# A change to a kernel

A Trainium2 kernel in raw Bass. Each change is traced through the code before it is run; then its result is given, and at the end why.

## The inputs

From the reference program:

~~~python
kernel_name = 'mk_xattn_ffn_d1_seqx_r8_0ee34e'
~~~

The reference program's inputs, by name, type and shape:

~~~text
x: float32 [16, 256, 128]
ctx_1024: float32 [16, 64, 128]
mask_1x1xSxS2_if1: int32 [1, 1, 256, 64]
L0_xattn_Wq: float32 [128, 128]
L0_xattn_Wk: float32 [128, 128]
L0_xattn_Wv: float32 [128, 128]
L0_xattn_Wo: float32 [128, 128]
L0_ffn_centroids: float32 [8, 128]
L0_ffn_routing_bias: float32 [8]
L0_ffn_Wfc_r: float32 [8, 512, 128]
L0_ffn_Wproj_r: float32 [8, 128, 512]
L0_ffn_Wfc_sh: float32 [2, 512, 128]
L0_ffn_Wproj_sh: float32 [2, 128, 512]
~~~

## The kernel

This version passes the check below. Parts that the changes do not touch are left out, as marked.

~~~python
import numpy as np
from contextlib import ExitStack
import concourse.bass as bass
from concourse import mybir
F32 = mybir.dt.float32
F16 = mybir.dt.float16
I32 = mybir.dt.int32
BF16 = mybir.dt.bfloat16
ALU = mybir.AluOpType
ACT = mybir.ActivationFunctionType
AX_X = mybir.AxisListType.X
AX_XY = mybir.AxisListType.XY
P = 128
D = 128
B, S, SK = 16, 256, 64
H, DK = 16, 8
HH = H // 2
PAIRS = B // 2
TILES = B * S // P
TP = TILES // PAIRS
UNITS = 2 * PAIRS
EXPERTS, SHARED = 8, 2
NE = EXPERTS + SHARED
F = 4 * D
FC = F // P
EPS = 1e-5
W_SCALE = 64.0
REGION = B * S + 2 * P
GT = 2 * P
MAX_TILES = (2 * B * S + EXPERTS * (GT - 1)) // GT
ROW = 2 * D + 2
NG = 8
ROUNDS, REST = divmod(MAX_TILES, NG)
QUAD = 4
GRP = 32
# ... lines 36 to 41 stand in the diff
QT = TILES // QUARTERS
WEIGHT_PARTS = ((0, 4), (4, 6), (6, NE), (SHARED, 6), (6, NE))
WEIGHT_UNITS = ((), ((3, 0),), ((3, 1),), ((3, 2),), ((3, 3),), ((4, 0),), ((4, 1),), ((4, 2), (4, 3)))
LN2_STEPS = 5
QUARTER = 4
BASICS, BUILT = 6, 22
SKIP = 1 << 20
NBANK = 8
BANK = 512
def xattn_moe_kernel(nc, x, ctx_t, wq_t, wk_t, wv_t, wo_t, cent_t, rbias, wfc_t, wproj_t, out, gathered, results):
    with ExitStack() as stack:
        def sb(name, shape, dt=F32):
            return stack.enter_context(nc.sbuf_tensor(name, shape, dt))
        def sem(name):
            return stack.enter_context(nc.semaphore(name))
        X = sb("X", [P, PAIRS, 2, 2, D])
        wo = sb("wo", [P, 2, 2, D])
        cent = sb("cent", [P, EXPERTS])
        centH = sb("centH", [P, EXPERTS], F16)
        centL = sb("centL", [P, EXPERTS], F16)
        bias8 = sb("bias8", [P, EXPERTS])
        ident = sb("ident", [P, P])
        negI = sb("negI", [P, P], BF16)
        eps = sb("eps", [P, 1])
        zero = sb("zero", [P, 1])
        tables = sb("tables", [P, 2])
        V = sb("V", [P, PAIRS, D])
        kRep = sb("kRep", [P, PAIRS, HH, SK], F16)
        spare = sb("spare", [P, 2 * ROW + 2 * 12 * TILES], F16)
        vPad = [sb(f"vPad{j}", [P, 2, HH * (GRP + DK)]) for j in range(2)]
        qRep = sb("qRep", [P, PAIRS, HH, S], F16)
        xn = sb("xn", [P, 2, TP, D])
        mv = sb("mv", [P, TILES, 2])
        sd = sb("sd", [P, TILES])
        rstd = sb("rstd", [P, TILES])
        shift = sb("shift", [P, TILES])
        stats = sb("stats", [P, 2 * TP, 6])
        mv2 = sb("mv2", [P, 2 * TP, 2])
        var2 = sb("var2", [P, 2 * TP])
        newton = sb("newton", [P, 2 * TP])
        rstd2 = sb("rstd2", [P, 2 * TP])
        rstd2p1 = sb("rstd2p1", [P, 2 * TP])
        half_var, neg_mean = sb("half_var", [P, 2 * TP]), sb("neg_mean", [P, 2 * TP])
        shift2 = sb("shift2", [P, 2 * TP])
        consts = sb("consts", [P, 3, 2 * TP])
        xs = sb("xs", [P, TILES, ROW], F16)
        Mx = sb("Mx", [P, 2, P], BF16)
        Z = sb("Z", [P, 2, P])
        rZ = sb("rZ", [P, 2, P])
        E = sb("E", [P, 4, HH, P, 2])
        oT = sb("oT", [P, 2, 2, P])
        x2 = sb("x2", [P, 2, TILES * P], F16)
        wfcH = sb("wfcH", [P, NE, F], F16)
        wfcL = sb("wfcL", [P, NE, F], F16)
        wprojH = sb("wprojH", [P, NE, FC * D], F16)
        wprojL = sb("wprojL", [P, NE, FC * D], F16)
        gate = sb("gate", [P, 2, TILES])
        ident16 = sb("ident16", [P, P], F16)
        before = sb("before", [P, P], BF16)
        ones16 = sb("ones16", [P, P], BF16)
        member = sb("member", [P, EXPERTS, TILES], BF16)
        newrow = sb("newrow", [P, EXPERTS, TILES])
        region = sb("region", [P, EXPERTS, TILES])
        tile_no = sb("tile_no", [P, MAX_TILES, EXPERTS])
        slot = sb("slot", [P, 2, TILES], I32)
        token = sb("token", [P, 2, TILES], I32)
        counts = sb("counts", [P, EXPERTS], I32)
        tiles_of = sb("tiles_of", [P, EXPERTS], I32)
        table = sb("table", [P, 2, -(-MAX_TILES // QUAD) * QUAD], I32)
        padding = spare[:, 0:2 * ROW].rearrange("p (s r) -> p s r", s=2)
        x2_flat = x2[:].rearrange("p l t -> p (l t)")
        x2_rest = x2_flat[:, B * S:].bitcast(F32)
        ctxT = x2_rest[:, 0:B * SK].rearrange("p (a b s) -> p a b s", a=PAIRS, b=2)
        xnT = x2_rest[:, B * SK:B * SK + 2 * TP * P].rearrange("p (j t) -> p j t", j=2)
        q_flat = qRep[:].rearrange("p a g q -> p (a g q)")
        xg = q_flat[:, 0:NG * 2 * ROW].rearrange("p (k s r) -> p k s r", k=NG, s=2)
        xgT = q_flat[:, NG * 2 * ROW:NG * 2 * ROW + 4 * GT].rearrange("p (k l q) -> p k l q", k=2, l=2)
        yk = q_flat.bitcast(F32).rearrange("p (a k t d) -> p a k t d", a=PAIRS, k=2, t=TP)
        E_flat = E[:].rearrange("p a g q o -> p (a g q o)")
        yg = E_flat[:, 0:NG * 2 * D].rearrange("p (k s d) -> p k s d", k=NG, s=2)
        NR = 12
        rt = E_flat[:, 0:NR * TILES * EXPERTS].rearrange("p (n t e) -> p n t e", n=NR, t=TILES)
        hid = sb("hid", [P, FC, BANK])
        q_rows = nc.dram_tensor("q_rows", (PAIRS, 2, P, 2 * S), F16, kind="Internal").ap()
        hidH, hidL = (E_flat[:, 4096 + 2048 * l:6144 + 2048 * l].bitcast(F16).rearrange(
            "p (j c n) -> p j c n", j=2, c=FC) for l in (0, 1))
        r1 = spare[:, 2 * ROW:2 * ROW + 2 * 12 * TILES].bitcast(F32).rearrange("p (n t) -> p n t", n=12)
        stats1 = Z[:].rearrange("p k q -> p (k q)")[:, 0:TILES * 6].rearrange("p (t s) -> p t s", s=6)
        xs_flat = xs[:].rearrange("p t r -> p (t r)")
        wqP = xs_flat[:, 0:2 * D].bitcast(F32)
        wq, wk, wv = (xs_flat[:, 4 * D + 2 * D * i:6 * D + 2 * D * i].bitcast(F32)
                      for i in range(3))
        row_of = [q_flat[:, a * HH * S:(a + 1) * HH * S] for a in range(PAIRS)]
        ks = row_of[4].rearrange("p (l h n) -> p l h n", l=2, h=2)
        qs = row_of[7].rearrange("p (j l n) -> p j l n", j=2, l=2)
        gH, gL = (x.rearrange("p j c n -> p j (c n)")[:, :, 0:FC * GT].rearrange("p j (c n) -> p j c n", c=FC)
                  for x in (hidH, hidL))
        select = row_of[5][:, 0:2 * QUARTER * P].rearrange("p (l g m) -> p l g m", l=2, g=QUARTER)
        raw_w = [E_flat[:, 6144:8192].rearrange("p (e n) -> p e n", n=F),
                 row_of[6].bitcast(F32).rearrange("p (e n) -> p e n", n=F),
                 hid[:],
                 xs_flat[:, 10 * D:10 * D + 4 * 2 * F].bitcast(F32).rearrange("p (e n) -> p e n", n=F),
                 x2_flat[:, 0:4 * 2 * F].bitcast(F32).rearrange("p (e n) -> p e n", n=F)]
        high_w, low_w = ([w[:, lo:hi] for w, (lo, hi) in zip(ws, WEIGHT_PARTS)] for ws in (
            (wfcH, wfcH, wfcH, wprojH, wprojH), (wfcL, wfcL, wfcL, wprojL, wprojL)))
        wproj_shared = [w[:, 0:SHARED].rearrange("p e n -> p (e n)").bitcast(F32) for w in (wprojH, wprojL)]
        hidden = [hid[:], q_flat[:, 12288:16384].bitcast(F32).rearrange("p (c n) -> p c n", c=FC)]
        sharedH, sharedL = (q_flat[:, at:at + 1024].rearrange("p (e n) -> p e n", e=SHARED) for at in (8192, 9216))
        iota8 = sb("iota8", [P, EXPERTS])
        banks = stack.enter_context(nc.psum_tensor("banks", [P, NBANK, BANK], F32))
        k_ps = [banks[:, i, :] for i in (0, 1)]
        v_ps = [banks[:, i, :] for i in (0, 1)]
        spread_ps = [[banks[:, 2 * i:2 * i + 2, :] for i in sides] for sides in ((1, 3), (0, 1))]
        t_ps = [banks[:, i, :] for i in (4, 5)]
        q_ps = [banks[:, i, :] for i in (6, 7)]
        t_in = t_ps + (PAIRS - 2) * [banks[:, 6, :]]
        q_in = q_ps + (PAIRS - 2) * [banks[:, 7, :]]
# ... lines 159 to 164 stand in the diff
                           for i in (0, 1))
        up_ps = [banks[:, i, :] for i in (0, 1, 2, 3)]
        dn_ps = [banks[:, i, :] for i in (4, 5)]
        g_ps = [banks[:, i, 0:BANK // 2].bitcast(F16).rearrange("p (l q) -> p l q", l=2) for i in (6, 7)]
        ctx_loaded, wq_loaded, wo_loaded = sem("ctx_loaded"), sem("wq_loaded"), sem("wo_loaded")
        x_loaded = [sem(f"x_loaded{q}") for q in range(4)]
        weights_loaded, small_loaded = [sem(f"weights_loaded{i}") for i in range(5)], sem("small_loaded")
        masks, shared_loaded = sem("masks"), sem("shared_loaded")
        k_ready, v_ready = sem("k_ready"), sem("v_ready")
        khi_ready, klo_ready, V_ready = sem("khi_ready"), sem("klo_ready"), sem("V_ready")
        select_ready, wqP_ready, inv_step = sem("select_ready"), sem("wqP_ready"), sem("inv_step")
        spread, spread_out = ([sem(f"{n}{i}") for i in range(2)] for n in ("spread", "spread_out"))
        q_stored = [sem(f"q_stored{j}") for j in range(2)]
        q_loaded = [sem(f"q_loaded{a}") for a in range(PAIRS)]
        qhi_ready, qlo_ready = sem("qhi_ready"), sem("qlo_ready")
        high_ready, low_ready = ([sem(f"{n}_ready{i}") for i in range(5)] for n in ("high", "low"))
        weight_scaled, raw_scaled = sem("weight_scaled"), [sem(f"raw_scaled{i}") for i in (3, 4)]
        ln_step = sem("ln_step")
        mv_ready, sd_ready, rstd_ready = sem("mv_ready"), sem("sd_ready"), sem("rstd_ready")
        xn_ready, xn1_ready, t_ready, xnT_ready, q_ready = (
            sem(n) for n in ("xn_ready", "xn1_ready", "t_ready", "xnT_ready", "q_ready"))
        vPad_ready = sem("vPad_ready")
        raw_ready, max_ready, s_ready = sem("raw_ready"), sem("max_ready"), sem("s_ready")
        exp_done, z_ready, rz_ready, attn_ready = (
            sem(n) for n in ("exp_done", "z_ready", "rz_ready", "attn_ready"))
        o_ready, oT_ready, y_ready, x_added = (sem(n) for n in ("o_ready", "oT_ready", "y_ready", "x_added"))
        xn2_ready, x2_added, t2_ready, hi_ready, lo_ready, x2_ready = (
            sem(n) for n in ("xn2_ready", "x2_added", "t2_ready", "hi_ready", "lo_ready", "x2_ready"))
        ln2_step, seed_ready, newton_step, rstd2_ready = (
            sem(n) for n in ("ln2_step", "seed_ready", "newton_step", "rstd2_ready"))
        route_ready, rstep, rneed, rexp = (sem(n) for n in ("route_ready", "rstep", "rneed", "rexp"))
        up_ready, h_ready, dn_ready, acc_done = (
            sem(n) for n in ("up_ready", "h_ready", "dn_ready", "acc_done"))
        late_ready, late_added = sem("late_ready"), sem("late_added")
# ... lines 199 to 204 stand in the diff
        padding_ready, padded = sem("padding_ready"), sem("padded")
        xg_loaded = [sem(f"xg_loaded{i}") for i in range(NG)]
        gT_ready, xgT_ready, gup_ready, gh_ready, gdn_ready, yg_ready = (
            sem(n) for n in ("gT_ready", "xgT_ready", "gup_ready", "gh_ready", "gdn_ready", "yg_ready"))
        yg_stored = [sem(f"yg_stored{i}") for i in range(NG)]
        yk_loaded = [sem(f"yk_loaded{i}") for i in range(PAIRS)]
        own_waits = sem("own_waits")
        gate_ready, gated = sem("gate_ready"), sem("gated")
        combined, combined_half = sem("combined"), sem("combined_half")
        stored = sem("stored")
        block = stack.enter_context(nc.Block())
        @block.sync
        def _(sp):
            sp.dma_start(ctxT, ctx_t).then_inc(ctx_loaded, 16)
            sp.dma_start(wk, wk_t).then_inc(ctx_loaded, 16)
            sp.dma_start(wv, wv_t).then_inc(ctx_loaded, 16)
            xv = x.rearrange("(q t p c) d -> q p t (c d)", q=4, p=P, c=2)
            Xv = X[:].rearrange("p (q a) b c d -> p q (a b) (c d)", q=4)
            for q in range(4):
                sp.dma_start(Xv[:, q], xv[q]).then_inc(x_loaded[q], 16)
                if q == 0:
                    sp.dma_start(wq, wq_t).then_inc(wq_loaded, 16)
            def load_weights(i):
                lo, hi = WEIGHT_PARTS[i]
                sp.dma_start(raw_w[i], (wfc_t, wproj_t)[i // 3][:, lo:hi]).then_inc(weights_loaded[i], 16)
            for part in range(3):
                load_weights(part)
            ov = out.rearrange("(a b p c) d -> p a b (c d)", a=PAIRS, p=P, c=2)
            Xo = X[:].rearrange("p a b c d -> p a b (c d)")
            sp.wait_ge(masks, BASICS)
            for b in range(2):
                for half in range(2):
                    for j in range(NGRP):
                        sp.dma_start(wo[GRP * j + 2 * DK * b:GRP * j + 2 * DK * (b + 1), b, half, :],
                                     wo_t[64 * half + 2 * DK * j:64 * half + 2 * DK * (j + 1), :]).then_inc(wo_loaded, 16)
            def store_q(n, j):
                sp.wait_ge(qlo_ready, 2 * n + j + 1)
                sp.dma_start(q_rows[2 * n + j].rearrange("l p n -> p l n"), qs[:, j]).then_inc(q_stored[j], 16)
            def load_q(n, j):
                pair = 2 * n + j
                sp.wait_ge(q_stored[j], 16 * n + 16)
                if pair == 6:
                    sp.wait_ge(low_ready[1], 2)
                if pair == 7:
                    sp.wait_ge(q_stored[0], 16 * n + 16)
                for l in range(2):
                    src = q_rows[pair, l].rearrange("(r g) n -> r (g n)", g=QUARTER)
                    for i in range(2):
                        sp.dma_start(qRep[2 * i + l:P:4, pair].rearrange("p g q -> p (g q)"), src
                                     ).then_inc(q_loaded[pair], 16)
            sp.dma_start(cent[:], cent_t).then_inc(small_loaded, 16)
            sp.dma_start(bias8[:], rbias).then_inc(small_loaded, 16)
            for j in range(2):
                store_q(0, j)
            for j in range(2):
                load_q(0, j)
            for part in range(3, 5):
                load_weights(part)
            for e in range(SHARED):
                sp.dma_start(wproj_shared[e], wproj_t[:, e]).then_inc(shared_loaded, 16)
            for n in range(1, PAIRS // 2):
                for j in range(2):
                    store_q(n, j)
# ... lines 268 to 301 left out
        def _(pool):
# ... lines 303 to 308 left out
            then(g.memset(ident[:], 0.0))
            then(g.affine_select(out=ident[:], in_=ident[:], compare_op=ALU.not_equal, fill=1.0, base=0,
# ... lines 311 to 358 left out
            def normalise(k, u):
                pool.wait_ge(rz_ready, u + 1)
                for half in range(2):
                    heads = E[:, k, half * HH // 2:half * HH // 2 + HH // 2]
                    g.tensor_tensor(heads, heads, rZ[:, k % 2, :].unsqueeze(1).unsqueeze(3).broadcast_to([P, HH // 2, P, 2]),
                                    ALU.mult).then_inc(attn_ready, 1)
            def inverse_deviation(n):
                pool.wait_ge(seed_ready, n + 1)
                y, z = rstd2[:], newton[:]
                ops = [(z, y, y, ALU.mult), (z, z, half_var[:], ALU.mult), (z, z, consts[:, 0], ALU.add),
                       (y, y, z, ALU.mult)] * 3
                ops += [(rstd2p1[:], y, consts[:, 1], ALU.add), (shift2[:], y, neg_mean[:], ALU.mult)]
# ... lines 371 to 399 left out
            pool.wait_ge(raw_ready, UNITS)
# ... lines 401 to 432 left out
        def _(act):
# ... lines 434 to 457 left out
            def spread_k_out(half):
                act.wait_ge(spread[0], half + 1)
                s.activation(kRep[:, :, half * QUARTER:half * QUARTER + 2].rearrange("p a g s -> p g a s"),
# ... lines 461 to 522 left out
            def exps(u, k, again):
                if again:
                    act.wait_ge(o_ready, u - 3)
                for i in range(2):
                    act.wait_ge(s_ready, 2 * u + i + 1)
                    s.activation(E[:, k, 4 * i:4 * i + 4].rearrange("p g q o -> p g o q"),
                                 scores[:, 2 * i:2 * i + 2].rearrange("p o (g q) -> p g o q", q=P), ACT.Exp,
                                 scale=DK ** -0.5).then_inc(exp_done, 1)
# ... lines 531 to 553 left out
            def four_units(n, first=False, second=False, third=False, last=False):
                for k in range(4):
# ... lines 556 to 565 left out
                    if first or second:
                        prologue_rest(u)
                    if k == 0 and not (first or second):
# ... lines 569 to 571 left out
                    if k > 1 and not (first or second):
# ... lines 573 to 575 left out
                    if k in (1, 2) and not (first or second):
# ... lines 577 to 579 left out
                if second:
                    act.wait_ge(low_ready[3], 4)
                if not (first or last):
                    second_norm(n - 1, 0, not second)
            four_units(0, first=True)
            four_units(1, second=True)
# ... lines 586 to 599 left out
            act.wait_ge(y_ready, UNITS - 3)
            copy_o(UNITS - 2, 0)
            sigmoid_exps(0)
            gelus(0, 0, False)
            act.wait_ge(y_ready, UNITS - 2)
            copy_o(UNITS - 1, 1)
# ... lines 606 to 674 left out
        def _(dve):
# ... lines 676 to 679 left out
            groups = ident[:].rearrange("p (b g x) -> p g b x", b=2, g=QUARTER)
# ... lines 681 to 699 left out
                dve.wait_ge(inv_step, i + 1)
                v.scalar_tensor_tensor(shift[:, tiles], mv[:, tiles, 0], -1.0, rstd[:, tiles], ALU.mult, ALU.mult
                                       ).then_inc(rstd_ready, 1)
            def first_norm():
                for i in range(TP):
                    last = v.tensor_scalar(xn[:, 0, i], X[:, 0, i // 2, i % 2, :], mv[:, i:i + 1, 0],
                                           rstd[:, i:i + 1], ALU.subtract, ALU.mult)
                last.then_inc(xn_ready, 1)
            def lows(part, lo, hi):
                for e in range(lo, hi):
                    dve.wait_ge(high_ready[part], e + 1)
                    v.scalar_tensor_tensor(low_w[part][:, e], raw_w[part][:, e], W_SCALE, high_w[part][:, e],
                                           ALU.mult, ALU.subtract).then_inc(low_ready[part], 1)
            def low_q(pair):
                dve.wait_ge(qhi_ready, pair + 1)
                v.tensor_tensor(qs[:, pair % 2, 1], q_in[pair], qs[:, pair % 2, 0], ALU.subtract).then_inc(qlo_ready, 1)
            def low_k(half):
                dve.wait_ge(khi_ready, half + 1)
                v.tensor_tensor(ks[:, 1, half], k_ps[half], ks[:, 0, half], ALU.subtract).then_inc(klo_ready, 1)
            def spread_k_out(half):
                dve.wait_ge(spread[1], half + 1)
                v.tensor_copy(kRep[:, :, half * QUARTER + 2:half * QUARTER + 4].rearrange("p a g s -> p g a s"),
                              spread_ps[half][1].rearrange("p g (a s) -> p g a s", s=SK)).then_inc(spread_out[1], 1)
            low_k(0)
            first_stats(0)
            low_k(1)
            inverse(0)
            first_norm()
            dve.wait_ge(wq_loaded, 16)
            v.tensor_copy(wqP.rearrange("p (h x g) -> p h x g", h=2, g=QUARTER),
                          wq.rearrange("p (h g x) -> p h x g", h=2, g=QUARTER)).then_inc(wqP_ready, 1)
            for half in range(2):
                spread_k_out(half)
            for pair in range(2):
                low_q(pair)
            first_stats(1)
            inverse(1)
            first_stats(2)
            first_stats(3)
            def pair_stats(n, j):
                step = LN2_STEPS * n + 2 * j
                own = range(j * TP, j * TP + TP)
                dve.wait_ge(x_added, 4 * n + 2 * j + 2)
                for i in own:
                    last = v.bn_stats(stats[:, i, :], X[:, 2 * n + j, i // 2 % 2, i % 2, :])
                last.then_inc(ln2_step, 1)
                dve.wait_ge(ln2_step, step + 1)
                dve.sem_inc(own_waits, 1)
                for i in own:
                    last = v.bn_aggr(mv2[:, i, :], stats[:, i, :])
                last.then_inc(ln2_step, 1)
            def deviation_seed(n, again):
                if again:
                    dve.wait_ge(xn2_ready, 2 * n)
                    dve.sem_inc(own_waits, 1)
                dve.wait_ge(ln2_step, LN2_STEPS * n + 4)
                v.tensor_scalar(var2[:], mv2[:, :, 1], EPS, None, ALU.add).then_inc(ln2_step, 1)
                dve.wait_ge(ln2_step, LN2_STEPS * n + 5)
                v.tensor_scalar(half_var[:], var2[:], -0.5, None, ALU.mult)
                v.tensor_scalar(neg_mean[:], mv2[:, :, 0], -1.0, None, ALU.mult)
                v.tensor_scalar(rstd2[:].bitcast(I32), var2[:].bitcast(I32), -0.5, float(0x5f3759df),
                                ALU.mult, ALU.add).then_inc(seed_ready, 1)
            def max_heads(u, k):
# ... lines 763 to 772 stand in the diff
                dve.wait_ge(y_ready, u + 1)
                v.tensor_tensor(X[:, pair, :, qh, :], X[:, pair, :, qh, :],
                                y_ps[:, 0:2 * D].rearrange("p (b d) -> p b d", b=2), ALU.add).then_inc(x_added, 1)
            def split_centroids():
                dve.wait_ge(small_loaded, 32)
                v.tensor_copy(centH[:], cent[:]).then_inc(rstep, 1)
                dve.wait_ge(rstep, 1)
                v.tensor_tensor(centL[:], cent[:], centH[:], ALU.subtract).then_inc(rstep, 1)
            def four_units(n, first, second):
                for k in range(4):
                    u = 4 * n + k
                    max_heads(u, k)
                    if first and k == 0:
                        inverse(2)
                        inverse(3)
                        lows(0, 0, 4)
                    if first and k == 1:
                        split_centroids()
                    if k == 3 and not first:
                        deviation_seed(n - 1, not second)
# ... lines 793 to 799 stand in the diff
                        add_attention(u - 3, (k + 1) % 2, 2 * n + (k - 3) // 2)
                    if k in (1, 2) and not first:
                        pair_stats(n - 1, k - 1)
            four_units(0, True, False)
            four_units(1, False, True)
# ... lines 805 to 811 stand in the diff
                                ).then_inc(late_ready, 1)
            def late_add(pair, j):
                xv = X[:, pair].rearrange("p b c d -> p (b c) d")
                v.tensor_tensor(xv, xv, xn[:, j], ALU.add).then_inc(late_added, 1)
            def add_shared(pair, j):
                if pair < LATE:
                    dve.wait_ge(x2_added, pair + 1)
                else:
                    dve.wait_ge(late_added, pair - LATE + 1)
                dve.wait_ge(dn_ready, SHARED * pair + SHARED)
                xv = X[:, pair].rearrange("p b c d -> p (b c d)")
                if pair < WHOLE:
                    v.tensor_tensor(xv, dn_ps[j], xv, ALU.add).then_inc(acc_done, 1)
                else:
                    v.scalar_tensor_tensor(xv, dn_ps[j], 1.0 / W_SCALE, xv, ALU.mult, ALU.add).then_inc(acc_done, 1)
            def low_hidden(i, c):
                dve.wait_ge(h32_ready, (i - HALVES) * FC + c + 1)
                dve.wait_ge(h_ready, i * FC + c + 1)
                if i > HALVES + 1:
                    dve.wait_ge(dn_ready, i - 1)
                v.tensor_tensor(hidL[:, i % 2, c], hid[:, c], hidH[:, i % 2, c], ALU.subtract
                                ).then_inc(hlo_ready, 1)
            steps = [2]
            def then(ins):
                steps[0] += 1
                ins.then_inc(rstep, 1)
                dve.wait_ge(rstep, steps[0])
            cum, tot = (rt[:, i].rearrange("p t e -> p (t e)").rearrange("p (e t) -> p e t", e=EXPERTS)
                        for i in (10, 11))
            def scores_in(portion):
                lo, hi = PORTIONS[portion]
                t, tok8 = slice(lo, hi), [P, hi - lo, EXPERTS]
                dve.wait_ge(route_ready, portion + 1)
                raw = r_ps[:, 0:(hi - lo) * EXPERTS].rearrange("p (t e) -> p t e", e=EXPERTS)
                v.tensor_copy(rt[:, 1, t], raw).then_inc(rneed, 1)
                v.tensor_tensor(rt[:, 2, t], raw, bias8[:].unsqueeze(1).broadcast_to(tok8), ALU.add
                                ).then_inc(rneed, 1)
            def choose(portion):
                lo, hi = PORTIONS[portion]
                t, tok8 = slice(lo, hi), [P, hi - lo, EXPERTS]
                def all8(x):
                    return x.unsqueeze(2).broadcast_to(tok8)
                def pick(scores_, slot, k):
                    then(v.tensor_reduce(r1[:, k, t], scores_, AX_X, ALU.max))
                    then(v.tensor_tensor(rt[:, slot, t], scores_, all8(r1[:, k, t]), ALU.is_equal))
                    then(v.tensor_tensor(rt[:, slot, t], rt[:, slot, t], iota8[:].unsqueeze(1).broadcast_to(tok8),
                                         ALU.mult))
                    then(v.tensor_reduce(r1[:, k + 1, t], rt[:, slot, t], AX_X, ALU.max))
                    then(v.tensor_tensor(rt[:, slot + 1, t], rt[:, slot, t], all8(r1[:, k + 1, t]), ALU.is_equal))
                dve.wait_ge(rexp, portion + 1)
                then(v.tensor_scalar(rt[:, 1:3, t], rt[:, 1:3, t], 1.0, None, ALU.add))
                then(v.reciprocal(rt[:, 4, t], rt[:, 2, t]))
                pick(rt[:, 4, t], 5, 0)
                then(v.scalar_tensor_tensor(rt[:, 7, t], rt[:, 6, t], -4.0, rt[:, 4, t], ALU.mult, ALU.add))
                pick(rt[:, 7, t], 8, 2)
                v.tensor_tensor(member[:, :, t].rearrange("p e t -> p t e"), rt[:, 6, t], rt[:, 9, t], ALU.add
                                ).then_inc(member_ready, 1)
            def place(portion):
                lo, hi = PORTIONS[portion]
                t = slice(lo, hi)
                dve.wait_ge(rank_ready, portion + 1)
                then(v.tensor_copy(tot[:, :, t], tot_ps[:, :, 0:hi - lo]))
                then(v.tensor_tensor_scan(rt[:, 10].rearrange("p t e -> p (t e)"),
                                          newrow[:].rearrange("p e t -> p (e t)"),
                                          rt[:, 11].rearrange("p t e -> p (t e)"), 0.0, ALU.mult, ALU.add))
# ... lines 877 to 880 left out
                then(v.tensor_tensor(c, c, rank_ps[:, :, 0:hi - lo], ALU.add))
                then(v.tensor_tensor(c, c, region[:, :, t], ALU.add))
                for k, hot in enumerate((6, 9)):
                    then(v.tensor_tensor(rt[:, 5, t], rt[:, hot, t], c.rearrange("p e t -> p t e"), ALU.mult))
                    then(v.tensor_reduce(r1[:, 9, t], rt[:, 5, t], AX_X, ALU.add))
# ... lines 886 to 895 left out
            add_attention(UNITS - 3, 1, PAIRS - 2)
            add_attention(UNITS - 2, 0, PAIRS - 1)
            choose(0)
            add_attention(UNITS - 1, 1, PAIRS - 1)
# ... lines 900 to 905 left out
            dve.wait_ge(x_added, UNITS)
# ... lines 907 to 915 left out
            then(v.tensor_scalar(var2[:], mv2[:, :, 1], EPS, None, ALU.add))
            then(v.tensor_scalar(y.bitcast(I32), var2[:].bitcast(I32), -0.5, float(0x5f3759df), ALU.mult, ALU.add))
            for _ in range(3):
                then(v.scalar_tensor_tensor(z, y, -0.5, y, ALU.mult, ALU.mult))
                then(v.scalar_tensor_tensor(z, z, 1.0, var2[:], ALU.mult, ALU.mult))
                then(v.scalar_tensor_tensor(y, z, 1.5, y, ALU.add, ALU.mult))
# ... lines 922 to 945 left out
            then(v.tensor_scalar(tiles_of[:], r1[:, 9, 0:EXPERTS], float(GT - 1), None, ALU.add))
# ... lines 947 to 949 left out
            for e in range(1, EXPERTS):
                then(v.tensor_tensor(end[:, e:e + 1], end[:, e - 1:e], nt[:, e:e + 1], ALU.add))
# ... lines 952 to 960 left out
            for n, hot in enumerate((6, 9)):
                then(v.tensor_tensor(rt[:, 5], rt[:, hot], rt[:, 3], ALU.mult))
                then(v.tensor_reduce(r1[:, 4 + n], rt[:, 5], AX_X, ALU.add))
            then(v.tensor_tensor(passed, tile_no[:], end.unsqueeze(1).broadcast_to(wide), ALU.is_ge))
            then(v.tensor_tensor(spent, passed, nt.unsqueeze(1).broadcast_to(wide), ALU.mult))
            then(v.tensor_reduce(ej, passed, AX_X, ALU.add))
            then(v.tensor_reduce(sj, spent, AX_X, ALU.add))
            then(v.tensor_tensor(rj, tile_no[:, :, 0], sj, ALU.subtract))
            then(v.tensor_scalar(rj, rj, float(GT), None, ALU.mult))
            then(v.scalar_tensor_tensor(rj, ej, float(REGION), rj, ALU.mult, ALU.add))
# ... lines 971 to 989 left out
            then(v.tensor_tensor(r1[:, 7], r1[:, 4], r1[:, 5], ALU.add))
# ... lines 991 to 1028 left out
            for a in range(PAIRS):
                dve.wait_ge(yk_loaded[a], 16)
                for i in range(TP):
                    xv = X[:, a, i // 2, i % 2, :]
                    last = v.scalar_tensor_tensor(xv, yk[:, a, 0, i], gate[:, 0, a * TP + i:a * TP + i + 1], xv,
                                                  ALU.mult, ALU.add)
# ... lines 1035 to 1038 left out
                v.tensor_tensor(xv, xv, yk[:, a, 1].rearrange("p t d -> p (t d)"), ALU.add).then_inc(combined, 1)
        @block.tensor
        def _(pe):
# ... lines 1042 to 1058 left out
            pe.wait_ge(select_ready, 2)
            for half in range(2):
                spread_k(half)
            def project_v():
                pe.wait_ge(spread_out[0], 2)
                for i in range(2):
                    for p in range(4):
                        last = t.matmul(v_ps[i][:, D * p:D * p + D], ctxT[:, 4 * i + p].rearrange("p b s -> p (b s)"), wv,
                                        start=True, stop=True)
                    last.then_inc(v_ready, 1)
            pe.wait_ge(masks, BASICS)
            pe.wait_ge(wqP_ready, 1)
            def transposes(pair):
                pe.wait_ge((xn_ready, xn1_ready)[pair % 2], pair // 2 + 1)
                if pair == 2:
                    pe.wait_ge(qlo_ready, 1)
                if pair > 2:
                    pe.wait_ge(xnT_ready, pair)
                for i in range(TP):
                    last = t.transpose(t_in[pair][:, P * i:P * i + P], xn[:, pair % 2, i, :], ident[:])
                last.then_inc(t_ready, 1)
            def project_q(pair):
                pe.wait_ge(xnT_ready, pair + 1)
                if pair > 1:
                    pe.wait_ge(qlo_ready, pair)
                for half in range(2):
                    for b in range(2):
                        last = t.matmul(q_in[pair][64 * b:64 * b + 64, S * half:S * half + S],
                                        wqP[:, 64 * half:64 * half + 64], xnT[:, pair % 2, S * b:S * b + S],
                                        start=True, stop=True)
                last.then_inc(q_ready, 1)
            for pair in range(2):
                transposes(pair)
            pe.wait_ge(spread_out[1], 1)
            for pair in range(2):
                project_q(pair)
            project_v()
            pe.wait_ge(masks, BUILT)
            def keep_going(count):
                for _ in range(count):
                    t.matmul(y_ps[:, 0:P], ident[:], ident[:], start=True, stop=True)
            def prologue_rest(u):
                if 0 < u < PAIRS - 1:
                    project_q(u + 1)
                if u < PAIRS - 2:
                    transposes(u + 2)
            def raw_scores(u, k, pair, first):
                for i in range(2):
                    if not first:
                        pe.wait_ge(exp_done, 2 * u + i - 1)
                    for odd in range(2):
                        for g in range(QUARTER):
                            at = 2 * g + i
                            for b in range(2):
                                r = slice(GRP * (2 * b + odd), GRP * (2 * b + odd) + GRP)
                                last = t.matmul(scores[64 * b:64 * b + 64, 2 * i + odd, P * g:P * g + P],
                                                kRep[r, pair, QUARTER * i + g],
                                                qRep[r, pair, at, P * (k % 2):P * (k % 2) + P],
                                                start=(g == 0), stop=False, skip_group_check=True)
                last.then_inc(raw_ready, 1)
            def minus_max(u, k):
                pe.wait_ge(max_ready, u + 1)
                for i in range(4):
                    last = t.matmul(scores[:, i, :], negI[:], Mx[:, k % 2, :].unsqueeze(1).broadcast_to([P, 4, P]),
# ... lines 1123 to 1128 stand in the diff
                    for j in range(NGRP):
                        at = 2 * j * (GRP + DK) + odd * GRP
                        last = t.matmul(o_ps[GRP * j:GRP * j + GRP, P * half:P * half + P],
                                        vPad[k // 2][:, half, at:at + GRP], E[:, k, half * HH // 2 + j, :, odd],
                                        start=(odd == 0), stop=(odd == 1))
                if half:
                    last.then_inc(o_ready, 1)
            def project_out(u, k, first):
                pe.wait_ge(oT_ready, u + 1)
                if not first:
                    pe.wait_ge(x_added, u)
                for b in range(2):
                    for half in range(2):
                        last = t.matmul(y_ps[:, D * b:D * b + D], oT[:, k % 2, half], wo[:, b, half],
                                        start=(half == 0), stop=(half == 1))
                last.then_inc(y_ready, 1)
            for side in range(2):
                pe.wait_ge(spread_out[side], 2)
            pe.wait_ge(V_ready, 2)
            def four_units(n, first=False, inputs=False):
                for k in range(4):
                    u = 4 * n + k
# ... lines 1151 to 1156 stand in the diff
                        keep_going(4)
                    if n == 2 and k == 2:
# ... lines 1159 to 1166 stand in the diff
                            pe.wait_ge(vPad_ready, 2 * n + k // 2)
                        if first and k == 3:
                            pe.wait_ge(oT_ready, 1)
# ... lines 1170 to 1176 stand in the diff
                            weighted_values(u - 2, (k - 2) % 4, half)
            def ffn_transposes(pair, again):
                if pair < LATE:
                    pe.wait_ge(lo_ready, pair + 1)
                else:
                    pe.wait_ge(late_ready, pair - LATE + 1)
                if pair == LATE:
                    pe.wait_ge(slot_ready, 1)
                if again:
                    pe.wait_ge(x2_ready, pair)
                for l in range(2):
                    for i in range(TP):
                        last = t.matmul(t2_ps[:, l, P * i:P * i + P], xs[:, pair * TP + i, D * l:D * l + D],
                                        ident16[:], start=True, stop=True)
                last.then_inc(t2_ready, 1)
            keep_going(20)
            four_units(0, True)
            four_units(1)
            for n in range(2, PAIRS // 2):
                four_units(n, inputs=True)
            pe.wait_ge(vPad_ready, PAIRS)
            pe.wait_ge(rstep, 2)
            for part, (lo, hi) in enumerate(WEIGHT_PARTS):
                pe.wait_ge(low_ready[part], hi - lo)
            pe.wait_ge(shared_loaded, 16 * SHARED)
            def route(portion):
                lo, hi = PORTIONS[portion]
                pe.wait_ge(x2_ready, hi // TP)
                for i in range(lo, hi):
                    tok = slice(P * i, P * i + P)
                    o = r_ps[:, EXPERTS * (i - lo):EXPERTS * (i - lo) + EXPERTS]
                    t.matmul(o, x2[:, 0, tok], centL[:], start=True, stop=False)
                    t.matmul(o, x2[:, 1, tok], centH[:], start=False, stop=False)
                    last = t.matmul(o, x2[:, 0, tok], centH[:], start=False, stop=True)
                last.then_inc(route_ready, 1)
            def ranks(portion):
                lo, hi = PORTIONS[portion]
                pe.wait_ge(member_ready, portion + 1)
                t.matmul(rank_ps[:, :, 0:hi - lo], before[:], member[:, :, lo:hi], start=True, stop=True)
                t.matmul(tot_ps[:, :, 0:hi - lo], ones16[:], member[:, :, lo:hi], start=True, stop=True
                         ).then_inc(rank_ready, 1)
            def shared_up(pair, e, i, c, first=False):
                if not first:
                    pe.wait_ge(h_ready, i * FC + c - 3)
                f = slice(c * P, c * P + P)
                tok = bass.ds(pair * BANK, BANK)
                t.matmul(up_ps[c], wfcH[:, e, f], x2[:, 1, tok], start=True, stop=False)
                t.matmul(up_ps[c], wfcL[:, e, f], x2[:, 0, tok], start=False, stop=False)
                t.matmul(up_ps[c], wfcH[:, e, f], x2[:, 0, tok], start=False, stop=True).then_inc(up_ready, 1)
            def shared_expert(pair, j, e, i, dn_reused=True, first=False, last=False, ranks_at=(), late_pair=None):
                for c in range(FC):
                    if c == 0:
                        if not first:
                            shared_up(pair, e, i, FC - 1)
                    elif not last:
                        shared_up(pair + e, 1 - e, i + 1, c - 1)
                    pe.wait_ge(h_ready, i * FC + c + 1)
                    if c == 0 and e == 0 and dn_reused:
                        pe.wait_ge(acc_done, pair - 1)
                    for q in range(TP):
                        last_product = t.matmul(dn_ps[j][:, P * q:P * q + P], hidden[e][:, c, P * q:P * q + P],
                                                wproj_shared[e][:, c * D:c * D + D],
                                                start=(e == 0 and c == 0 and q == 0),
                                                stop=(e == 1 and c == FC - 1), skip_group_check=True)
# ... lines 1241 to 1245 left out
            pe.wait_ge(exp_done, 2 * UNITS)
# ... lines 1247 to 1249 left out
            project_out(UNITS - 3, 1, False)
            for half in range(2):
                weighted_values(UNITS - 2, 2, half)
            project_out(UNITS - 2, 2, False)
            for half in range(2):
                weighted_values(UNITS - 1, 3, half)
            project_out(UNITS - 1, 3, False)
# ... lines 1257 to 1396 left out
~~~

## The check

Each version is built for the chip and then run in the instruction-level simulator with its race detector on. The run must end, and the outputs must be finite and agree with the reference within bounds. A version can fail by a data race, a semaphore race, a deadlock, NaN or inf, wrong values, a read of memory that it has not written, or a refusal by the build. The simulator fills memory that was never written with NaN and refuses most reads of bytes that still belong to an earlier tile. The race detector takes semaphore waits and drains, with what follows from them, as order. Queue order serves between TensorE's matmuls and transposes, except in the row-tile case below; on another engine it does not order a compute instruction's write after an earlier compute instruction's read, whatever the distance. It also counts as data races, when nothing orders them, two engines on one PSUM bank and 32-partition quadrant, reads included; two matmuls from different row tiles of one tiling mode into one bank and quadrant; and two Pool instructions in which different Q7 cores both read or both write the same 16 partitions, the cores being counted from each operand's start partition. A wait on an engine's compute instruction covers its earlier compute instructions. Most reads of SBUF or PSUM bytes last written under another tensor's name are refused, padding included.

## Change 1, to the kernel above

~~~diff
--- before.py
+++ after.py
@@ -36,6 +36,7 @@
 NGRP = P // GRP
 LATE = PAIRS // 2
 WHOLE = 5
+SUMMED = 4
 HALVES = SHARED * WHOLE
 PORTIONS = ((0, TILES // 2), (TILES // 2, TILES))
 QUARTERS = 4
@@ -159,6 +160,7 @@
         scores = banks[:, 0:4, :]
         o_ps = banks[:, 4, :]
         y_ps = banks[:, 5, :]
+        z_ps = banks[:, 5, 2 * P:3 * P]
         t2_ps = banks[:, 6:8, :]
         r_ps = banks[:, 6, :]
         rank_ps, tot_ps = (banks[:, 6, i * 256:i * 256 + 256].rearrange("p (e t) -> p e t", e=EXPERTS)
@@ -199,6 +201,7 @@
         h32_ready, hlo_ready, gh32_ready, ghlo_ready = (
             sem(n) for n in ("h32_ready", "hlo_ready", "gh32_ready", "ghlo_ready"))
         shared_high, shared_low = sem("shared_high"), sem("shared_low")
+        zsum_ready, zhalf_ready = sem("zsum_ready"), sem("zhalf_ready")
         member_ready, rank_ready, slot_ready, token2_ready, table_ready = (
             sem(n) for n in ("member_ready", "rank_ready", "slot_ready", "token2_ready", "table_ready"))
         scattered = [sem(f"scattered{i}") for i in range(QUARTERS)]
@@ -763,10 +766,18 @@
                 dve.wait_ge(raw_ready, u + 1)
                 v.tensor_reduce(Mx[:, k % 2, :], scores.rearrange("p b (h q) -> p q (b h)", q=P),
                                 AX_X, ALU.max).then_inc(max_ready, 1)
-            def sum_heads(u, k):
+            def sum_heads(u, k, halved):
                 dve.wait_ge(exp_done, 2 * u + 2)
-                v.tensor_reduce(Z[:, k % 2, :], E[:, k].rearrange("p g q o -> p q g o"), AX_XY,
-                                ALU.add).then_inc(z_ready, 1)
+                if halved:
+                    z = Z[:, k % 2, :]
+                    v.tensor_reduce(z, E[:, k, QUARTER:HH].rearrange("p g q o -> p q g o"), AX_XY,
+                                    ALU.add).then_inc(zhalf_ready, 1)
+                    dve.wait_ge(zhalf_ready, u - SUMMED + 1)
+                    dve.wait_ge(zsum_ready, u - SUMMED + 1)
+                    v.tensor_tensor(z, z, z_ps, ALU.add).then_inc(z_ready, 1)
+                else:
+                    v.tensor_reduce(Z[:, k % 2, :], E[:, k].rearrange("p g q o -> p q g o"), AX_XY,
+                                    ALU.add).then_inc(z_ready, 1)
                 dve.wait_ge(z_ready, u + 1)
                 v.reciprocal(rZ[:, k % 2, :], Z[:, k % 2, :]).then_inc(rz_ready, 1)
             def add_attention(u, qh, pair):
@@ -793,7 +804,7 @@
                     if not (first and k == 0):
                         if not (first and k < 3):
                             dve.wait_ge(attn_ready, 2 * u - 4)
-                        sum_heads(u - 1, (k - 1) % 4)
+                        sum_heads(u - 1, (k - 1) % 4, not (first or second and k == 0))
                     if first and k or second and k < 3:
                         low_q(u + 1)
                     if not (first and k < 3):
@@ -805,7 +816,7 @@
             with dve.Fori(2, PAIRS // 2) as n:
                 four_units(n, False, False)
             dve.wait_ge(attn_ready, 2 * UNITS - 4)
-            sum_heads(UNITS - 1, 3)
+            sum_heads(UNITS - 1, 3, False)
             def late_low(pair, j):
                 tiles = slice(pair * TP, pair * TP + TP)
                 v.tensor_tensor(xs[:, tiles, D:2 * D], xn[:, j], xs[:, tiles, 0:D], ALU.subtract
@@ -1123,6 +1134,14 @@
                                     start=False, stop=True, skip_group_check=True)
                     if i % 2:
                         last.then_inc(s_ready, 1)
+            def half_sum(u, k):
+                pe.wait_ge(exp_done, 2 * u + 1)
+                pe.wait_ge(z_ready, u)
+                for g in range(QUARTER):
+                    for odd in range(2):
+                        last = t.matmul(z_ps, ident[:], E[:, k, g, :, odd], start=(g == 0 and odd == 0),
+                                        stop=(g == QUARTER - 1 and odd == 1))
+                last.then_inc(zsum_ready, 1)
             def weighted_values(u, k, half):
                 pe.wait_ge(attn_ready, 2 * u + half + 1)
                 for odd in range(2):
@@ -1151,6 +1170,8 @@
                     if k % 2 == 0:
                         pe.wait_ge(q_loaded[2 * n + k // 2], 64)
                     raw_scores(u, k, 2 * n + k // 2, first and k == 0)
+                    if u > SUMMED:
+                        half_sum(u - 1, (k - 1) % 4)
                     if u < PAIRS:
                         prologue_rest(u)
                     if first and k == 0:
@@ -1159,8 +1180,6 @@
                         pe.wait_ge(qlo_ready, PAIRS)
                     if k > 1 and inputs:
                         ffn_transposes(2 * n - 6 + k, n > 2 or k > 2)
-                    if u >= PAIRS:
-                        project_out(u - 3, (k - 3) % 4, False)
                     values = not (first and k < 2)
                     if values:
                         if k % 2 == 0:
@@ -1170,7 +1189,7 @@
                     minus_max(u, k)
                     if first and k == 3:
                         pe.wait_ge(wo_loaded, 16 * 4 * NGRP)
-                    if 3 <= u < PAIRS:
+                    if u >= 3:
                         project_out(u - 3, (k - 3) % 4, u == 3)
                     if values:
                         for half in range(2):
~~~

### Trace

1. Hunks, in order.
 - Constant `SUMMED = 4`.
 - `z_ps = banks[:, 5, 2 * P:3 * P]`: bank 5, columns 256 to 383, all partitions.
 - Semaphores `zsum_ready` and `zhalf_ready`.
 - DVE `sum_heads` gains `halved`: it reduces heads 4 to 7 of `E` into `Z`, then adds `z_ps`.
 - The DVE caller passes `not (first or second and k == 0)`; the last call passes False.
 - PE `half_sum`: eight identity matmuls of heads 0 to 3 into `z_ps`.
 - PE calls `half_sum(u - 1, ...)` after `raw_scores` when `u > SUMMED`.
 - PE `project_out(u - 3)` for `u >= PAIRS` moves from before `minus_max` to after it.

2. Sizes: P = 128, PAIRS = 8, UNITS = 16, HH = 8, QUARTER = 4. `y_ps` is bank 5, and `project_out` writes columns 0 to 255 of it. `z_ps` follows with 128 fp32 columns and ends at 384 of 512, so no bytes overlap. `z_ps` and `y_ps` nevertheless share one bank in all four quadrants.

3. Which units are halved? On DVE at n = 0, `first` gives False. At n = 1, k = 0 (u = 4), `sum_heads(3)` is whole. At u = 5, `sum_heads(4)` is halved, and so on to u = 15 with `sum_heads(14)`. The final unit 15 is whole. On PE, u > 4 gives `half_sum(4)` at u = 5 through `half_sum(14)` at u = 15. Eleven on each side. For unit 4 the wait is `u - SUMMED + 1` = 1, and for unit 14 it is 11, matching the increments of `zsum_ready` and `zhalf_ready`.

4. Are the values right? `exps` with i = 0 fills heads 0 to 3 of `E[:, k]`, and `half_sum` reads g 0 to 3 after `exp_done >= 2 * u + 1`. DVE reduces `QUARTER:HH` after both halves. The identity as stationary operand passes E through, and eight matmuls accumulate g and odd, so the sum covers 8 heads by 2. The first matmul has start=True, which writes all 128 columns before any read. The operands are fp32 in SBUF with output in PSUM. The DVE add takes only one PSUM tensor input and writes SBUF. Legal and complete.

5. Does start=True harm another group in bank 5? The Trainium skill's PSUM page says a first matmul clears written bits over the whole bank, not data. Each group in `project_out` and in `half_sum` finishes before the next group of the same queue begins, so no open sum is lost.

6. Is there a cycle? `half_sum(4)` at PE u = 5 waits `exp_done` 9 and `z_ready` 4. The latter is DVE's `sum_heads(3)` at u = 4, which needs `exp_done` 8 and an earlier `attn_ready` of 4. None of these needs PE work from after `raw_scores(5)`. DVE at u = 5 first does `max_heads(5)`, whose `raw_ready` 6 has already been given, and then `sum_heads(4)` waits for `zsum_ready` 1. No cycle appears in the printed lines.

7. Is E protected? Pool `normalise` waits `rz_ready`, which follows `z_ready`, which follows `zsum_ready`. So PE's read of E is finished before Pool overwrites it. This closes by `dve.wait_ge(zsum_ready, u - SUMMED + 1)`.

8. Can `half_sum` write bank 5 while DVE reads `y_ps`? Take u = 5. DVE at u = 4 runs `max_heads(4)`, `sum_heads(3)` (giving `z_ready` 4 and then the reciprocal), `low_q(5)`, and only then `add_attention(1)`. That last call waits `y_ready` 2 and reads `y_ps[:, 0:2 * D]`. PE at u = 4 runs `minus_max(4)`, `project_out(1)` giving `y_ready` 2, then `weighted_values(2)` waiting `attn_ready` 6. At u = 5 it runs `raw_scores(5)` waiting `exp_done` 9 and 10, then `half_sum(4)`.

9. Test each wait for an order after `add_attention(1)`.
 - `z_ready` 4 precedes it in DVE order.
 - `exp_done` 10 comes from `exps(4)`, which needs `s_ready` 10, hence `max_ready` 5, which DVE also issues earlier.
 - `attn_ready` 6 needs `rz_ready` 3, earlier again.
 - The printed PE wait on `x_added` before this point is `x_added >= 1`, in `project_out(1)`; the needed value is 2.
 So `half_sum(4)` writes bank 5 with nothing printed ordering it after the DVE read of bank 5. Some ACT lines are left out, but the printed lines of `exps` wait only on `o_ready` and `s_ready`.

10. The opposite pair: `project_out(u - 3)` against the DVE read of `z_ps`. At u = 5 PE passes `minus_max(5)` on `max_ready` 6, then `project_out(2)` waits `oT_ready` 3 and `x_added` 2. DVE issues `max_heads(5)` before `sum_heads(4)`, and the add that reads `z_ps` gives `z_ready` 5. No wait in `minus_max` or `project_out` names `z_ready` 5. `oT_ready` 3 stems from unit 2's values, and `x_added` 2 from the DVE's previous iteration. PE may therefore write columns 0 to 255 of bank 5 while DVE reads columns 256 to 383.

11. Does the move of `project_out` close this for u >= 8? At u = 8 it stands after `max_ready` 9, but `sum_heads(7)` follows `max_heads(8)` on DVE. The move puts the write after the maximum, not after the read of `z_ps`. The same exposure holds through u = 15.

12. Do disjoint columns save it? The skill's PSUM page says a TensorE write and a VectorE access collide by bank and quadrant, even on disjoint columns, and the check counts that as a data race. Both accesses span all 128 partitions.

13. The arithmetic, counts and liveness hold. The shared bank 5 does not: two pairs of PE writes and DVE reads lack an order from u = 5 onward. Missing order is independent of the schedule, so the forecast is a race report on bank 5 at the first halved unit, before any wrong output could be compared.

Verdict before the run: it fails with a data race (chance of passing: 4 in 100).

### Result

The version failed with a data race.

~~~text
PsumBankConflict: PSUM bank conflict (core 0): PE WRITE(banks) and the earlier DVE READ(banks) both use PSUM bank 5, partitions 0-31, and nothing orders them: the earlier instruction is DVE instruction #113 and engine PE is only synchronized with DVE instructions through #110.
Prior Instruction I-2152 : DVE TensorTensor wait:S[y_ready]>=2 out=[dt.float32@X_set+128:[[4096, 128], [256, 2], [1, 128]]] in=[dt.float32@X_set+128:[[4096, 128], [256, 2], [1, 128]], dt.float32@banks_set+2560:[[4096, 128], [1, 256]]] op=AluOpType.add  update:S[x_added]++1
Current Instruction I-3689 :  PE Matmult wait:S[z_ready]>=4 out=[dt.float32@banks_set+2816:[[4096, 128], [1, 128]]] in=[dt.float32@E_set:[[8192, 128], [2, 128]], dt.float32@ident_set:[[128, 128], [1, 128]]] start_tensor_calc=True stop_tensor_calc=False tile_size=(128, 128) tile_position=(0, 0) 
~~~

## Trying a fix

Step 9 found this: I-3689 is `half_sum(4)`, whose `z_ready` 4 does not cover DVE #113, the `y_ready` 2 read in `add_attention(1)`; its `x_added` 2 does. Step 10's converse pair needs `z_ready` before `project_out`. Bank 5 stays because every other bank is in use.

~~~diff
--- before.py
+++ after.py
@@ -1138,4 +1138,5 @@
                 pe.wait_ge(exp_done, 2 * u + 1)
                 pe.wait_ge(z_ready, u)
+                pe.wait_ge(x_added, u - 2)
                 for g in range(QUARTER):
                     for odd in range(2):
@@ -1190,4 +1191,6 @@
                     if first and k == 3:
                         pe.wait_ge(wo_loaded, 16 * 4 * NGRP)
+                    if u > SUMMED:
+                        pe.wait_ge(z_ready, u)
                     if u >= 3:
                         project_out(u - 3, (k - 3) % 4, u == 3)
~~~

`half_sum(4)` to `half_sum(14)` now wait for `x_added` 2 to 12, and the later `project_out` calls wait for the add that reads `z_ps`. DVE issues `sum_heads(u - 1)` before `add_attention(u - 3)`, so neither wait closes a printed cycle. The last `z_ready` 15 also covers the tail. The remaining risk is a left-out ACT or Pool wait, likely one affected by moving `project_out`, or a second race that the first hid. Chance of passing: 85 in 100.

The patched version passed the check.

The run confirms that the two waits remove the reported race and that no left-out wait closes a cycle with them; the patched version was not run on a chip. The patch cures the fault and keeps the change whole. It gives up the overlap of `half_sum` with `add_attention`, and of `project_out` with the sum that reads `z_ps`. The older `z_ready` wait in `half_sum` is now implied. Neither wait was tested alone, so the run does not show that the second was needed.

## Why change 1 failed

The rule is the check's bank-and-quadrant rule, which the Trainium skill's PSUM page also states, disjoint columns included. Before the change, every `project_out` call but its first waited on `x_added`, and `keep_going` wrote the bank only before the first of these reads. If the two accesses overlap, a chip raises `PSUM_COLLISION` and colliding reads return wrong data, so this is not only a checker objection.

The trace in hindsight. Steps 8 and 9 decided it, and they hold. Step 9 noted left-out ACT lines that could have added an order; the message settles that they add none for this pair. The second pair, in steps 10 and 11, was not reached in the failing run, and part of the ACT code behind `oT_ready` is left out, so it stands as likely in the failing version. The patched version orders it with `pe.wait_ge(z_ready, u)`, which at u = 5 asks for 5.

To carry over. When a change gives a PE result a spare part of a PSUM bank that another result already uses, check every two accesses to the bank by different engines that share a 32-partition quadrant, in both directions, by the semaphore values that the later one has waited for; disjoint columns are no protection.
